# A change to a kernel

A Trainium2 kernel in raw Bass. Each change is traced through the code before it is run; then its result is given, and at the end why.

## The inputs

From the reference program:

~~~python
kernel_name = 'mk_gnn_preln_d2_gnn_r32_376f50'
~~~

The reference program's inputs, by name, type and shape:

~~~text
x: float32 [50000, 128]
src: int32 [25000]
dst: int32 [25000]
edge_attr_64: float32 [25000, 64]
L0_gnn_W_embed: float32 [128, 128]
L0_gnn_a_src: float32 [4, 32]
L0_gnn_a_dst: float32 [4, 32]
L0_gnn_W_lin: float32 [128, 128]
L0_gnn_bias: float32 [128]
L1_gnn_W1: float32 [320, 128]
L1_gnn_b1: float32 [128]
L1_gnn_W2: float32 [128, 128]
L1_gnn_b2: float32 [128]
L1_gnn_Wa: float32 [64, 1]
L1_gnn_ba: float32 [1]
~~~

## The kernel

This version passes the check below. Parts that the changes do not touch are left out, as marked.

~~~python
from contextlib import ExitStack
import concourse.bass as bass
from concourse import mybir
F32 = mybir.dt.float32
BF16 = mybir.dt.bfloat16
I32 = mybir.dt.int32
U8 = mybir.dt.uint8
ALU = mybir.AluOpType
ACT = mybir.ActivationFunctionType
AX_X = mybir.AxisListType.X
P = 128
D = 128
HEADS = 4
HD = D // HEADS
COLS_PER_IT = 4
ROWS = 8
NODES_PER_IT = P * ROWS
SLOPE = 0.2
EPS = 1e-5
BIG = 3.0e38
def gnn_program(nc, x, src, dst, bond, w_embed, a_src, a_dst, w_lin, bias0, w1, b1, w2, b2, wa, ba, out):
    N = x.shape[0]
    E = src.shape[0]
    BOND = bond.shape[1]
    COLS = -(-E // P)
    COLS += -COLS % COLS_PER_IT
    ITS = COLS // COLS_PER_IT
    FULL = E // COLS
    TAIL = E - FULL * COLS
    LAST = FULL
    assert FULL == P - 1 and 0 < TAIL < COLS and ITS % 2 == 1
    assert ITS == -(-N // NODES_PER_IT) and (NODES_PER_IT * ITS - N) % ROWS == 0
    PAD = N + P - 1
    def node0(it):
        return N - NODES_PER_IT if isinstance(it, int) and it == ITS - 1 else NODES_PER_IT * it
    def past(k):
        return not isinstance(k, int) or k > 0
    ROWS_OUT = N + 4 * P
    W = 2 * D
    halves = out.rearrange("n (s d) -> (n s) d", s=2)
    bonds2 = nc.dram_tensor("bond_rows", (2 * P * COLS, BOND), F32, kind="Internal").ap()
    bonds = bonds2[0:P * COLS, :]
    PIECES = 50
    assert E % PIECES == 0 and E // PIECES * BOND % P == 0
    ranked = nc.dram_tensor("ranked_edges", (P * COLS, 2), I32, kind="Internal").ap()
    spill = nc.dram_tensor("base_rows", (P, COLS * D), F32, kind="Internal").ap()
    ctx = ExitStack()
    with ctx:
        def sb(name, shape, dt=F32):
            return ctx.enter_context(nc.sbuf_tensor(name, shape, dt))
        def sem(name):
            return ctx.enter_context(nc.semaphore(name))
        ps = [ctx.enter_context(nc.psum_tensor(f"bank{i}", [P, 512], F32)) for i in range(8)]
        G4 = COLS_PER_IT
        HW = D + HEADS
        H = sb("H", [P, COLS * HW])
        H3 = H[:, :].rearrange("p (j w) -> p j w", w=HW)
        Z = H3[:, :, D:HW]
        BD = sb("BD", [P, COLS * BOND])
        XE = sb("XE", [P, 2, COLS_PER_IT, 2, D])
        XN = sb("XN", [P, 2, ROWS, D])
        R = sb("R", [P, 16, D])
        TS = sb("TS", [P, 2, 512])
        O = sb("O", [P, 2, ROWS, D])
        BS = sb("BS", [P, 2, COLS_PER_IT, D])
# ... lines 66 to 84 left out
        ZD = sb("ZD", [P, COLS, HEADS])
        sx = sb("sx", [P, 4, COLS_PER_IT], I32)
        ident = sb("ident", [P, P])
        ltri = sb("ltri", [P, 2 * P])
        utri = sb("utri", [P, P])
# ... lines 90 to 93 left out
        wls = sb("wls", [P, D + HEADS])
        w1s = sb("w1s", [P, 3, D])
        w2s = BD[:, 12288:12288 + D]
        abr = BD[:, 11776:11776 + 2 * D].rearrange("p (k d) -> p k d", k=2)
# ... lines 98 to 105 left out
        LN = 24
# ... lines 107 to 110 left out
        SPLIT = 112
        CH = 32
        NCH = P // CH
# ... lines 114 to 132 left out
        def col(j):
            return bass.ds(j * HW, D)
        AHEAD = 3
        STOP = ITS + AHEAD
        XA = [t.rearrange("p (g q d) -> p g q d", g=G4, q=4) for t in (Nf, Of, Rw, Xf)]
# ... lines 138 to 140 left out
        def edge(it, g):
            return G4 * (it - AHEAD) + g
        def edge_gathers(pool, it, landed):
            for c in range(G4):
                if it >= AHEAD + 4:
                    pool.wait_ge(out_taken, G4 * (it - 4) + c + 1)
                for s in range(2):
                    pool.indirect_dma_start(XA[it % 4][:, c, SRC - s, :], None, x,
                                            bass.IndirectOffsetOnAxis(gidx[:, edge(it, c), s:s + 1], 0),
                                            bounds_check=None, oob_is_err=False).then_inc(landed[c], 16)
        def load_nodes(sp, it):
            sp.dma_start(XA[it % 4][:, :, 0:2, :].rearrange("p g q d -> p g (q d)"),
                         x[node0(it):node0(it) + NODES_PER_IT, :].rearrange("(p g r) c -> p g (r c)", g=G4, r=2)
                         ).then_inc(ld_xn[it % 4], 16)
# ... lines 155 to 188 left out
        def setup_scalar(act):
# ... lines 190 to 200 left out
            act.dma_start(abr[:, 1, :], a_dst.rearrange("(o h) d -> o (h d)", o=1).to_broadcast([P, D])).then_inc(ld_w, 16)
            act.dma_start(w1s[:, 0, :], w1[0:D, :]).then_inc(ld_w, 16)
            act.dma_start(w1s[:, 1, :], w1[D:2 * D, :]).then_inc(ld_w, 16)
            act.dma_start(w1s[0:BOND, 2, :], w1[2 * D:2 * D + BOND, :]).then_inc(ld_w, 16)
            act.dma_start(w2s[:, :], w2).then_inc(ld_w, 16)
            act.dma_start(wabr[:, :], wa.rearrange("c o -> o c").to_broadcast([P, BOND])).then_inc(ld_w, 16)
# ... lines 207 to 209 left out
        def setup_gpsimd(pool):
            nc.gpsimd.memset(ones, 1.0).then_inc(tri_init, 1)
            pool.wait_ge(tri_init, 1)
            for t, pattern, mult, op in ((ident, [[-1, P]], 1, ALU.is_equal), (ltri[:, P:2 * P], [[-1, P]], 1, ALU.is_gt),
                                         (utri, [[1, P]], -1, ALU.is_gt)):
                nc.gpsimd.affine_select(out=t[:, 0:P], in_=ones, compare_op=op, fill=0.0, base=0,
                                        pattern=pattern, channel_multiplier=mult).then_inc(consts, 1)
            nc.gpsimd.memset(ltri[:, 0:P], 1.0).then_inc(consts, 1)
            nc.gpsimd.iota(spare[:, :], [[2 * P, G4]], base=2 * N + 1, channel_multiplier=2,
                           allow_small_or_imprecise_dtypes=True).then_inc(consts, 1)
            nc.gpsimd.iota(lane, [[1, COLS]], base=0, channel_multiplier=0,
                           allow_small_or_imprecise_dtypes=True).then_inc(lanes_set, 1)
            pool.wait_ge(ix_known, 1)
            edge_gathers(pool, AHEAD, [ld_xe[AHEAD % 4][c] for c in range(G4)])
            pool.wait_ge(order_known, 1)
            with pool.If(pool.value_load(unsorted[0:1, 0:1]) > 0):
# ... lines 226 to 229 left out
                with pool.Fori(0, COLS) as j:
# ... lines 231 to 235 left out
                    pool.indirect_dma_start(ranked, bass.IndirectOffsetOnAxis(rank1[:, 0:1], 0), pair1[:, :], None,
                                            bounds_check=lim, oob_is_err=True).then_inc(ranked_out, 16)
                    pool.indirect_dma_start(bonds, bass.IndirectOffsetOnAxis(rank1[:, 0:1], 0), bond1[:, :], None,
                                            bounds_check=lim, oob_is_err=True).then_inc(ranked_out, 16)
                    pool.wait_ge(ranked_out, 32 * j + 32)
                    pool.sem_inc(rank_go, 1)
# ... lines 242 to 245 left out
        def setup_tensor(pe):
            pe.wait_ge(consts, 4)
            pe.wait_ge(checked, 1)
            nc.tensor.matmul(ps[0][:, 0:1], ltri[:, 0:P], down[:, :], start=True, stop=True).then_inc(summed, 1)
        def setup_vector(dve):
            links = [0]
            def link(ins):
                links[0] += 1
                ins.then_inc(wchain, 1)
                dve.wait_ge(wchain, links[0])
# ... lines 256 to 278 left out
            link(nc.vector.tensor_copy(mid, rest))
            nc.vector.tensor_scalar(brow, high, ident[0:3, 0:1], None, ALU.mult)
            link(nc.vector.tensor_tensor(rest, rest, mid, ALU.subtract))
            link(nc.vector.scalar_tensor_tensor(brow, mid, ident[0:3, 1:2], brow, ALU.mult, ALU.add))
            for layer in range(2):
                c = 3 + layer
                nc.vector.scalar_tensor_tensor(b3[:, layer, 0:c * D].rearrange("p (c d) -> p c d", d=D),
                                               rest[:, layer, :].unsqueeze(1).to_broadcast([3, c, D]), ident[0:3, 2:3],
                                               brow[:, layer, :].unsqueeze(1).to_broadcast([3, c, D]), ALU.mult, ALU.add
                                               ).then_inc(b_parts, 1)
# ... lines 289 to 293 left out
                def chain(ins):
                    chained[0] += 1
                    ins.then_inc(counted, 1)
                    dve.wait_ge(counted, chained[0])
# ... lines 298 to 307 left out
                    def chain_j(ins):
                        n[0] += 1
                        ins.then_inc(counted, 1)
                        dve.wait_ge(counted, per * j + (base + n[0]))
# ... lines 312 to 343 left out
        def mean_of(slot):
            return st3[:, slot, :, 1]
        def spread_of(slot):
            return st3[:, slot, :, 2]
        def stats(tile_ap, t):
            return nc.vector.bn_stats(stc[:, t, :], tile_ap)
        def moments(link, par, lo, hi, done):
            link(nc.vector.tensor_tensor(sm[:, lo:hi], stc[:, lo:hi, 1], stc[:, lo:hi, 4], ALU.subtract))
            nc.vector.tensor_tensor(sa[:, par, lo:hi], stc[:, lo:hi, 1], stc[:, lo:hi, 4], ALU.add)
            nc.vector.tensor_tensor(sc[:, lo:hi], stc[:, lo:hi, 2], stc[:, lo:hi, 5], ALU.add)
            link(nc.vector.tensor_tensor(sm[:, lo:hi], sm[:, lo:hi], sm[:, lo:hi], ALU.mult))
            nc.vector.scalar_tensor_tensor(var[:, par, lo:hi], sm[:, lo:hi], D / 4.0, sc[:, lo:hi], ALU.mult, ALU.add).then_inc(done, 1)
        def scales(link, par, lo, hi, done):
            link(nc.vector.reciprocal(rstd[:, par, lo:hi], std[:, par, lo:hi]))
            nc.vector.scalar_tensor_tensor(nmr[:, par, lo:hi], sa[:, par, lo:hi], -0.5, rstd[:, par, lo:hi],
                                           ALU.mult, ALU.mult).then_inc(done, 1)
        def root(par, lo, hi, done):
            nc.scalar.activation(std[:, par, lo:hi], var[:, par, lo:hi], ACT.Sqrt, bias=epsc[:, 0:1], scale=1.0 / D).then_inc(done, 1)
        def upto(it, last):
            return not isinstance(it, int) or it <= last
# ... lines 364 to 367 left out
        def cols_of(it):
            return bass.ds(it * G4 * D, G4 * D)
        def load_base(sp, it, u):
            sp.dma_start(BS4[u].rearrange("p c d -> p (c d)"), spill[:, cols_of(it)]).then_inc(ld_b[u], 16)
        OT = [BD[:, u * 3072:(u + 1) * 3072].rearrange("p (g w) -> p g w", g=G4) for u in range(4)]
        st_o = [[sem(f"l0_stored{u}{half}") for half in range(2)] for u in range(4)]
        st_b = [sem(f"l0_spilled{u}") for u in range(4)]
        var_ready, std_ready, norm_ready, re_ready, rn_ready = (sem(n) for n in (
            "l0_var", "l0_std", "l0_norm", "l0_edge_rows", "l0_node_rows"))
        t_ready, ts_ready, mm_done, h_taken, out_taken = (sem(n) for n in (
            "l0_transposed", "l0_ts", "l0_products", "l0_h_taken", "l0_out_taken"))
        h1_ready, rows_done = sem("l0_h1"), sem("l0_rows")
        prepared, vchain = sem("l0_prepared"), sem("l0_vchain")
        psT, psA, psB = ps[0:2], ps[2:4], ps[4:8]
        def every4(eng, body):
            for it in range(ITS):
                body(it, it % 4, it // 4)
        def nodes(it):
            return 0 <= it < ITS
        def edges(it):
            return AHEAD <= it < STOP
        def ahead(it):
            return it < ITS
        def rows_turn(it):
            return ITS + (1, 2, 4)[it - ITS]
        def late_turn(it):
            return ITS + (3, 5, 6)[it - ITS]
        def edge_turns(it):
            return it // 4 + (it % 4 >= AHEAD)
        def rows_stored(eng, *slots):
            for u in slots:
                for half in range(2):
                    eng.wait_ge(st_o[u][half], 16 * (ITS // 4 + 2 * (u == (ITS - 1) % 4)))
                eng.wait_ge(st_b[u], 16 * (ITS // 4 + (u == (STOP - 1) % 4)))
        def base_rows(u, g):
            return OT[u][:, g, 0:4 * D].rearrange("p (r s d) -> p r s d", r=2, s=2)[:, :, 1, :]
        def rows_gpsimd(pool):
            for it in range(AHEAD + 1, STOP):
                edge_gathers(pool, it, ld_xe[it % 4])
        def rows_sync(sp, flag):
            def store(it, half):
                u = it % 4
                sp.wait_ge(rows_done, 2 * it + half + 1)
                rows = out[node0(it):node0(it) + NODES_PER_IT, :].rearrange("(p g r) w -> p g (r w)", g=G4, r=2)
                p0 = (NODES_PER_IT * ITS - N) // ROWS if it == ITS - 1 else 0
                for lo, hi in ((p0, 32), (32, P)) if p0 else ((0, P),):
                    sp.dma_start(rows[lo:hi, 2 * half:2 * half + 2, :], OT[u][lo:hi, 2 * half:2 * half + 2, 0:4 * D]
                                 ).then_inc(st_o[u][half], 16)
            for it in range(STOP):
                u = it % 4
                if nodes(it - 3):
# ... lines 419 to 433 left out
            for u in range(4):
                sp.wait_ge(st_b[u], 16 * (ITS // 4 + (u == (STOP - 1) % 4)))
            for half in range(2):
                sp.wait_ge(st_o[1][half], 16 * (ITS // 4))
            for n in range(4):
                load_base(sp, n, n)
        def rows_vector(dve):
            links = [0]
            def link(ins):
                links[0] += 1
                ins.then_inc(prepared, 1)
                dve.wait_ge(prepared, links[0])
# ... lines 446 to 458 left out
            def measure_rows(it, g):
                dve.wait_ge(out_taken, G4 * it + g + 1)
                return nc.vector.bn_stats(st[:, (it + 3) % 4, 8 + g, :], base_rows(it % 4, g).rearrange("p r d -> p d r"))
            def center_src(it):
                u = it % 4
                nc.vector.tensor_tensor(XA[u][:, :, SRC, :], XA[u][:, :, SRC, :],
                                        mean_of(u)[:, SRC:16:4].unsqueeze(2).to_broadcast([P, G4, D]), ALU.subtract)
            def scale_dst(it, g):
                u, t = it % 4, 4 * g + DST
                nc.vector.tensor_scalar(OT[u][:, g, 4 * D:5 * D], XA[u][:, g, DST, :], rstd[:, u, t:t + 1], nmr[:, u, t:t + 1],
                                        ALU.mult, ALU.add).then_inc(re_ready, 1)
            def scales(u, lo, hi, turn):
                dve.wait_ge(std_ready, turn)
                nc.vector.reciprocal(rstd[:, u, lo:hi], std[:, u, lo:hi]).then_inc(vchain, 1)
                dve.wait_ge(vchain, turn)
                nc.vector.scalar_tensor_tensor(nmr[:, u, lo:hi], mean_of(u)[:, lo:hi], -1.0, rstd[:, u, lo:hi],
                                               ALU.mult, ALU.mult).then_inc(norm_ready, 1)
            def source_scales(it):
                nc.vector.tensor_copy(rsrc[:, edge(it, 0):edge(it, G4)], rstd[:, it % 4, SRC:16:4])
# ... lines 478 to 491 left out
            def add_rows(it, half):
                dve.wait_ge(h1_ready, 2 * it + half + 1)
                rows = OT[it % 4][:, 2 * half:2 * half + 2, 0:4 * D].rearrange("p g (r s d) -> p g r s d", r=2, s=2)
                nc.vector.tensor_tensor(rows[:, :, :, 1, :], rows[:, :, :, 1, :], rows[:, :, :, 0, :], ALU.add).then_inc(rows_done, 1)
            far = float(2 ** 20)
            e, off, hends = BD[:, 9760:9760 + COLS], BD[:, 9956:9956 + COLS], BD[:, 10240:10240 + COLS]
            def edge_ends():
                nc.vector.tensor_scalar(hmask[:, :], key0[:, :], key0[:, 0:1], None, ALU.is_equal)
                link(nc.vector.tensor_tensor(same[:, 1:COLS], key0[:, 1:COLS], key0[:, 0:COLS - 1], ALU.is_equal))
                nc.vector.tensor_scalar(e[:, 0:COLS - 1], nsame[:, 0:COLS - 1], -1.0, 1.0, ALU.mult, ALU.add)
                link(nc.vector.tensor_scalar(e[:, COLS - 1:COLS], key0[:, COLS - 1:COLS], nextf[:, 0:1], None, ALU.not_equal))
                link(nc.vector.tensor_tensor(hends, e, hmask[:, :], ALU.mult))
            def scatter_rows():
                nc.vector.tensor_reduce(hashead[:, :], hends, AX_X, ALU.add)
                link(nc.vector.tensor_tensor(emask[:, :], e, hends, ALU.subtract))
                nc.vector.tensor_scalar(nextf[:, :], hashead[:, :], -far, far, ALU.mult, ALU.add)
                link(nc.vector.tensor_scalar(off, emask[:, :], -far, far, ALU.mult, ALU.add))
                nc.vector.tensor_tensor(sidx[:, :], off, key0[:, :], ALU.add)
                link(nc.vector.tensor_tensor(hidx[:, :], nextf[:, :], key0[:, 0:1], ALU.add))
                nc.vector.tensor_scalar(key1[:, :], key1[:, :], 2.0, 1.0, ALU.mult, ALU.add)
            def logit_weights():
                dve.wait_ge(ld_w, 16 * 11)
                for k, res in ((0, wes[:, D:D + HEADS]), (1, wls[:, D:D + HEADS])):
                    prod = BD[:, 10752 + k * D:10752 + (k + 1) * D]
                    link(nc.vector.tensor_tensor(prod, wes[:, 0:D], abr[:, k, :], ALU.mult))
                    link(nc.vector.tensor_reduce(res, prod.rearrange("p (h d) -> p h d", h=HEADS), AX_X, ALU.add))
            def end_masks():
                nc.vector.tensor_scalar(breaks[:, :], same_all, -1.0, BIG, ALU.add, ALU.mult)
                link(nc.vector.tensor_scalar(hend[:, :], nsame, -1.0, 1.0, ALU.mult, ALU.add))
                nc.vector.tensor_tensor(hend[:, 0:COLS - 1], hend[:, 0:COLS - 1], hmask[:, 0:COLS - 1], ALU.mult)
                link(nc.vector.tensor_tensor(hend[:, COLS - 1:COLS], hmask[:, COLS - 1:COLS], hashead[:, :], ALU.mult))
            rs4 = rsrc.unsqueeze(2).to_broadcast([P, COLS, HEADS])
            MOST = COLS - 2 * G4
            def scaled_logits(lo, hi):
                dve.wait_ge(h_taken, hi)
                return nc.vector.tensor_tensor(Z[:, lo:hi, :], Z[:, lo:hi, :], rs4[:, lo:hi, :], ALU.mult)
            def summed_logits(lo, hi):
                return nc.vector.tensor_tensor(Z[:, lo:hi, :], Z[:, lo:hi, :], ZD[:, lo:hi, :], ALU.add)
            def leaky_logits(lo, hi):
                return nc.vector.scalar_tensor_tensor(Z[:, lo:hi, :], Z[:, lo:hi, :], SLOPE, Z[:, lo:hi, :], ALU.mult, ALU.max)
            def running_max(h, lo, hi):
                first = run[:, lo - 1:lo, h] if lo else -BIG
                return nc.vector.tensor_tensor_scan(run[:, lo:hi, h], pen[:, lo:hi], Z[:, lo:hi, h], first, ALU.add, ALU.max)
            PIECE = 4 * G4
# ... lines 536 to 538 left out
            def logits(it, step):
                for k, (lo, hi) in enumerate(pieces):
                    late = k == len(pieces) - 1
                    if not late and it != (hi - 1) // G4 + AHEAD + 2 + step or late and it != STOP - 1:
                        continue
                    dve.wait_ge(prepared, waiting[0])
# ... lines 545 to 556 left out
            def body(it):
# ... lines 558 to 567 left out
                if ahead(it + 1):
                    scales((it + 1) % 4, 0, LN if nodes(it - 2) else 16, it + 2)
                    if edges(it + 1):
                        source_scales(it + 1)
                elif it + 1 == ITS:
                    scales(ITS % 4, 16, LN, rows_turn(ITS))
                if ahead(it + 2):
# ... lines 575 to 630 left out
            measure(2, 0, 2)
            for it in range(STOP):
                body(it)
            take(STOP - 1, G4 - 1)
            dve.wait_ge(h_taken, COLS)
            link(scaled_logits(MOST, COLS))
# ... lines 637 to 646 left out
                hs = slice(2 * n, 2 * n + 2)
                nc.vector.tensor_tensor(Z[:, :, hs], Z[:, :, hs], run[:, :, hs], ALU.subtract).then_inc(s_shift, 1)
            for h in range(HEADS):
                dve.wait_ge(s_exp, 1 + h // 2)
                if h % 2 == 0:
                    dve.wait_ge(s_shift, 1 + h // 2)
                last = nc.vector.tensor_tensor_scan(run[:, :, h], same, Z[:, :, h], 0.0, ALU.mult, ALU.add)
            link(last)
            for h in range(HEADS):
                last = nc.vector.tensor_tensor_scan(run[:, ::-1, h], nsame[:, ::-1], run[:, ::-1, h], 0.0, ALU.mult, ALU.max)
            link(last)
        def rows_scalar(act):
            def take_h(it, g):
                act.wait_ge(mm_done, G4 * it + g + 1)
                nc.scalar.copy(H3[:, edge(it, g):edge(it, g) + 1, :], psA[g % 2][:, 0:HW].unsqueeze(1)).then_inc(h_taken, 1)
            def root(u, lo, hi, turn):
                act.wait_ge(var_ready, turn)
                nc.scalar.activation(std[:, u, lo:hi], spread_of(u)[:, lo:hi], ACT.Sqrt, bias=epsc[:, 0:1],
                                     scale=1.0 / D).then_inc(std_ready, 1)
            def scale_nodes(it, g):
                u = it % 4
                if g % 2 == 0 and nodes(it - 4):
                    act.wait_ge(st_o[u][g // 2], 16 * (it // 4))
                for r in range(2):
                    t = 4 * g + r
                    last = nc.scalar.activation(OT[u][:, g, 2 * r * D:(2 * r + 1) * D], XA[u][:, g, r, :], ACT.Identity,
                                                bias=nmr[:, u, t:t + 1], scale=rstd[:, u, t:t + 1])
                last.then_inc(rn_ready, 1)
            def normal_rows(it, g):
                u, slot = it % 4, (it + 3) % 4
                for r in range(2):
                    t = 16 + 2 * g + r
                    w = 2 * r * D
                    last = nc.scalar.activation(OT[u][:, g, w:w + D], OT[u][:, g, w + D:w + 2 * D], ACT.Relu,
                                                bias=nmr[:, slot, t:t + 1], scale=rstd[:, slot, t:t + 1])
                if g % 2:
                    last.then_inc(h1_ready, 1)
            def body(it):
                for g in range(G4):
                    act.wait_ge(t_ready, G4 * it + g + 1)
                    if G4 * it + g >= 2:
                        act.wait_ge(mm_done, G4 * it + g - 1)
                    lo, hi = 0 if nodes(it) else 2 * D, 4 * D if edges(it) else 2 * D
                    nc.scalar.activation(TS[:, g % 2, lo:hi], psT[g % 2][:, lo:hi], ACT.Relu).then_inc(ts_ready, 1)
                    if g == 0 and edges(it - 1):
                        take_h(it - 1, G4 - 1)
                    if g and edges(it):
                        take_h(it, g - 1)
                    if g < 2 and nodes(it):
                        scale_nodes(it, g + 2)
                    if g >= 2 and nodes(it + 1):
                        scale_nodes(it + 1, g - 2)
                    if g == 0 and it + 1 < STOP:
                        act.wait_ge(norm_ready, it + 2 if ahead(it + 1) else rows_turn(it + 1))
                    if nodes(it - 2):
                        normal_rows(it - 2, g)
                    if g == 3 and ahead(it + 2):
                        root((it + 2) % 4, 0, LN if nodes(it - 1) else 16, it + 3)
                    if g == 3 and it + 2 == ITS:
                        root(ITS % 4, 16, LN, rows_turn(ITS))
                    if g == 1 and edges(it + 1) and not ahead(it + 1):
                        if nodes(it - 1):
                            root((it + 2) % 4, 16, LN, rows_turn(it + 2))
                        root((it + 1) % 4, 0, 16, late_turn(it + 1))
            for n in range(2):
                root(n, 0, 16, n + 1)
            act.wait_ge(norm_ready, 1)
            scale_nodes(0, 0)
            scale_nodes(0, 1)
            for it in range(STOP):
                if it == 2:
                    act.wait_ge(dummy_rows, 16 * 4)
                    act.wait_ge(bond_tail, 16)
                body(it)
            take_h(STOP - 1, G4 - 1)
            nc.scalar.activation(std[:, 0, 0:1], epsc[:, :], ACT.Exp)
            for n in range(2):
                hs = slice(2 * n, 2 * n + 2)
                act.wait_ge(s_shift, n + 1)
                nc.scalar.activation(Z[:, :, hs], Z[:, :, hs], ACT.Exp).then_inc(s_exp, 1)
        def rows_tensor(pe):
            def flip(it, g):
                u = it % 4
                if edges(it):
                    pe.wait_ge(re_ready, edge(it, g) + 1)
                if nodes(it):
                    pe.wait_ge(rn_ready, G4 * it + g + 1)
                if G4 * it + g >= 2:
                    pe.wait_ge(ts_ready, G4 * it + g - 1)
                rows = (OT[u][:, g, 0:D], OT[u][:, g, 2 * D:3 * D], OT[u][:, g, 4 * D:5 * D], XA[u][:, g, SRC, :])
                for q in range(0 if nodes(it) else 2, 4 if edges(it) else 2):
                    last = nc.tensor.transpose(psT[g % 2][:, q * D:(q + 1) * D], rows[q], ident[:, :])
                last.then_inc(t_ready, 1)
            def product(it, g):
                a, b, t = psA[g % 2], psB[g], TS[:, g % 2, :]
                if it:
                    pe.wait_ge(out_taken, G4 * it + g - 3)
                if edges(it) and edge(it, g) >= 2:
                    pe.wait_ge(h_taken, edge(it, g) - 1)
                lo, hi = 0 if nodes(it) else 2 * D, 3 * D + HEADS if edges(it) else 2 * D
                nc.tensor.matmul(b[:, lo:hi], on3[:, :], b3[:, 0, lo:hi], start=True, stop=False, skip_group_check=True)
                pe.wait_ge(ts_ready, G4 * it + g + 1)
                if edges(it):
                    nc.tensor.matmul(a[:, 0:D + HEADS], t[:, SRC * D:(SRC + 1) * D], wes[:, :], start=True, stop=True, skip_group_check=True)
                if nodes(it):
                    for r in range(2):
                        last = nc.tensor.matmul(b[:, r * D:(r + 1) * D], t[:, r * D:(r + 1) * D], wls[:, 0:D],
                                                start=False, stop=r == 1 and not edges(it), skip_group_check=True)
                if edges(it):
                    last = nc.tensor.matmul(b[:, 2 * D:3 * D + HEADS], t[:, DST * D:(DST + 1) * D], wls[:, :],
                                            start=False, stop=True, skip_group_check=True)
                last.then_inc(mm_done, 1)
            flip(0, 0)
            pe.wait_ge(ld_w, 16 * 11)
            pe.wait_ge(b_parts, 1)
            for it in range(STOP):
                for g in range(G4):
                    if g < G4 - 1:
                        flip(it, g + 1)
                    elif it + 1 < STOP:
                        flip(it + 1, 0)
                    product(it, g)
        RO4 = [BD[:, a:a + 1024].rearrange("p (c w) -> p c w", w=W) for a in (3072, 0, 1024, 2048)]
        HR, TAILROW = BD[:, 8192:8448], BD[:, 8448:8576]
        DG = [BD[:, 8704 + u * 512:9216 + u * 512].rearrange("p (c q) -> p c q", q=P) for u in range(4)]
        TW, JOIN = BD[:, 10752:10752 + HW], BD[:, 10884:10884 + D]
        rec = BD[:, 11012:11076].rearrange("p (n c h) -> p n c h", n=4, h=HEADS)
        small = BD[:, 11076:11108].rearrange("p (n h) -> p n h", h=HEADS)
        tot, drop = small[:, 0:2, :], small[:, 2:4, :]
        w_head, w_tail, denom = small[:, 4, :], TW[:, D:HW], small[:, 5, :]
        m_h, m_t = (Nf[:, 512 + n * 256:768 + n * 256] for n in range(2))
        p_h, p_t = (Nf[:, 1024 + n * 256:1280 + n * 256] for n in range(2))
        carry_mask, tail_mask = Nf[:, 1536:1664], Nf[:, 1664:1792]
        work = Xf.rearrange("p (s h q) -> p s h q", s=2, q=256)
        sc_done = [sem(f"sc_done{u}") for u in range(4)]
        st_h = [sem(f"sc_kept{u}") for u in range(4)]
        (sc_x1, sc_var, sc_std, sc_norm, sc_h1, sc_rows, sc_chain, sc_carry, sc_heads, sc_tail, sc_tailrow) = (
            sem("sc_" + n) for n in ("x1", "var", "std", "norm", "h1", "rows", "chain", "carry", "heads",
                                     "tail", "tail_row"))
        sc_diag, sc_dgo, sc_picked, sc_keys, sc_ends, sc_drop, sc_weights, sc_masks, sc_tailw = (sem("sc_" + n) for n in (
            "diagonals", "diag_go", "picked", "keys", "ends", "drop", "weights", "masks", "tail_weighed"))
        sc_lgo = sem("sc_load_go")
        sc_gathers = sem("sc_gather_indices")
        FETCH = 4
        BC4 = [BD[:, 6144 + u * 256:6400 + u * 256] for u in range(4)]
        ld_c = [sem(f"ms_bonds{u}") for u in range(4)]
        def blk(it):
            return it * -1 + (ITS - 1)
        def load_bonds(sp, it, u):
            sp.dma_start(BC4[u], bonds.rearrange("(p j) c -> p (j c)", j=COLS)[:, bass.ds(blk(it) * (G4 * BOND), G4 * BOND)]
                         ).then_inc(ld_c[u], 16)
        def sums_sync(sp):
            def body(it, u, k):
                sp.wait_ge(sc_h1, it + 1)
                sp.wait_ge(sc_picked, it + 1)
                sp.sem_inc(sc_lgo, 1)
                if upto(it, ITS - 2):
                    sp.wait_ge(sc_x1, it + 2)
                else:
                    sp.wait_ge(sc_tailw, 1)
                sp.dma_start(H3[:, bass.ds(it * G4, G4), 0:D], RO4[u][:, :, 0:D]).then_inc(st_h[u], 16)
                if upto(it, ITS - 5):
                    load_base(sp, it + 4, u)
            every4(sp, body)
            sp.wait_ge(sc_rows, ITS + 1)
            sp.wait_ge(sc_gathers, 2)
            with nc.allow_non_contiguous_dma(reason="one index per partition"):
                for k in range(len(ROWED)):
                    sp.dma_start(srow[:, k * P:(k + 1) * P], ocol[:, k:k + 1]).then_inc(ld_srow, 16)
            sp.wait_ge(bond_rows, 16 * PIECES)
            sp.wait_ge(bond_tail, 16)
            for n in range(4):
                load_bonds(sp, n, n)
        def sums_vector(dve):
            PRE = 3
            STEPS = 10
            extra = [0]
            def mark(ins):
                ins.then_inc(sc_chain, 1)
            def body(it, u, k):
                before = past(k) or u
                base = PRE + STEPS * it + extra[0]
                more = upto(it, ITS - 2)
                def need(n):
                    dve.wait_ge(sc_chain, base + n)
                par, prev = u % 2, 1 - u % 2
                at = bass.ds(it * G4, G4)
                hv = H3[:, at, 0:D]
                pv = Z[:, at, :].unsqueeze(3).to_broadcast([P, G4, HEADS, HD])
                h3 = hv.rearrange("p c (h d) -> p c h d", d=HD)
                after = bass.ds(it * G4 + G4, G4)
                def step(c):
                    j = it * G4 + c
                    left_of = col(j if isinstance(it, int) and j == 0 else j - 1)
                    mark(nc.vector.scalar_tensor_tensor(H[:, col(j)], H[:, left_of], same[:, bass.ds(j, 1)], H[:, col(j)],
                                                        ALU.mult, ALU.add))
                need(0)
                mark(nc.vector.tensor_tensor(h3, h3, pv, ALU.mult))
                if before:
                    dve.wait_ge(sc_std, it)
                    mark(nc.vector.reciprocal(rstd[:, prev, 0:G4], std[:, prev, 0:G4]))
                else:
                    mark(nc.vector.memset(rstd[:, prev, 0:G4], 0.0))
# ... lines 850 to 907 left out
                def link(ins):
                    n[0] += 1
                    ins.then_inc(sc_chain, 1)
                    dve.wait_ge(sc_chain, n[0])
# ... lines 912 to 933 left out
            def weights():
                dve.wait_ge(sc_weights, 1)
                nc.vector.tensor_tensor(w_head, drop[:, 0, :], run[:, 0, :], ALU.mult)
                mark(nc.vector.tensor_tensor(w_tail, drop[:, 1, :], run[:, COLS - 1, :], ALU.mult))
                extra[0] += 1
# ... lines 939 to 947 left out
            def link(ins):
                n[0] += 1
                ins.then_inc(sc_chain, 1)
                dve.wait_ge(sc_chain, n[0])
            heads3 = "p (h d) -> p h d"
            def per_head(v):
                return v.unsqueeze(2).to_broadcast([P, HEADS, HD])
# ... lines 955 to 984 left out
        def sums_tensor(pe):
            pe.wait_ge(ts_ready, G4 * STOP)
            pe.wait_ge(h_taken, G4 * ITS)
            pe.wait_ge(s_shift, 2)
            for q in range(2):
                last = nc.tensor.transpose(ps[0][:, q * P:(q + 1) * P], key0[:, q * (COLS - 1):q * (COLS - 1) + 1].to_broadcast([P, P]),
                                           ident[:, :])
            last.then_inc(sc_keys, 1)
            for q in range(2):
                for h in range(HEADS):
                    last = nc.tensor.transpose(ps[1 + q][:, h * P:(h + 1) * P], edge_max[:, q, h:h + 1].to_broadcast([P, P]),
                                               ident[:, :])
            last.then_inc(sc_ends, 1)
            def body(it, u, k):
                pe.wait_ge(sc_diag, it + 1)
                pe.wait_ge(sc_x1, it + 1)
                for c in range(G4):
                    first = isinstance(it, int) and it == 0 and c == 0
                    final = isinstance(it, int) and it == ITS - 1 and c == G4 - 1
                    nc.tensor.matmul(ps[6][:, 0:D], DG[u][:, c, :], BS4[u][:, c, :], start=first, stop=final, skip_group_check=True)
                    last = nc.tensor.matmul(ps[5][:, 0:D], DG[u][:, c, :], H[:, col(it * G4 + c)], start=first, stop=final,
                                            skip_group_check=True)
                last.then_inc(sc_picked, 1)
            every4(pe, body)
            pe.wait_ge(sc_tailw, 1)
            nc.tensor.matmul(ps[7][:, 0:HW], carry_mask, TW, start=True, stop=True).then_inc(sc_carry, 1)
            pe.wait_ge(sc_h1, ITS + 1)
            nc.tensor.matmul(ps[7][:, 0:D], tail_mask, HR[:, 0:D], start=True, stop=True).then_inc(sc_tail, 1)
        def sums_scalar(act):
            def root(par, lo, hi, spread):
                nc.scalar.activation(std[:, par, lo:hi], spread, ACT.Sqrt, bias=epsc[:, 0:1], scale=1.0 / D).then_inc(sc_std, 1)
            def diagonals(it, u):
                act.sem_inc(sc_dgo, 1)
                for c in range(G4):
                    last = nc.scalar.activation(DG[u][:, c, :], ident[:, :], ACT.Copy, scale=hend[:, bass.ds(it * G4 + c, 1)])
                last.then_inc(sc_diag, 1)
            def body(it, u, k):
# ... lines 1022 to 1048 left out
            def body(it, u, k):
                pool.wait_ge(sc_rows, it + 1)
                for c in range(G4):
                    pool.indirect_dma_start(out, bass.IndirectOffsetOnAxis(sidx[:, it * G4 + c:it * G4 + c + 1], 0), RO4[u][:, c, :], None,
                                            bounds_check=lim, oob_is_err=False).then_inc(sc_done[u], 16)
# ... lines 1054 to 1062 left out
        HS, BT, HID, MS = (Nf[:, n * 512:(n + 1) * 512] for n in range(4))
        S2 = [O[:, u, :, :].rearrange("p r d -> p (r d)") for u in range(2)]
        UPD = [BS[:, u, :, :].rearrange("p c d -> p (c d)") for u in range(2)] + [TS[:, u, :] for u in range(2)]
# ... lines 1066 to 1068 left out
        HDST = Rw[:, 1280:1280 + G4 * D]
        WIDE = 1
        DOUBLED = 16
        SPREAD = ITS - 3
# ... lines 1073 to 1075 left out
        (ms_keys, ms_bond, ms_flip, ms_hs, ms_bt, ms_hid, ms_hidr, ms_msg, ms_scaled, ms_sum, ms_upd, ms_sgo,
         ms_sx, ms_chain, ms_col, ms_zb, ms_bw, ms_fill, ms_hd, ms_flipd, ms_add) = (sem("ms_" + n) for n in (
            "keys", "bond", "flip", "hs", "bt", "hid", "hidr", "msg", "scaled", "sum", "upd", "sgo",
            "sx", "chain", "col", "zb", "bw", "filled", "hd", "flipped_dst", "add"))
        ms_lgo = sem("ms_load_go")
        ROWED = range(5, ITS - 2, 5)
        LANE = G4 - 1
        SPAN = ROWED.step
        LOADED = 32
        ROWB = 4 * D
# ... lines 1086 to 1091 left out
        def by_rows(it, c):
            return it in ROWED and c == LANE
        def gathered(it):
            return 16 * sum(not by_rows(n, c) for n in range(it % 4, it + 1, 4) for c in range(G4))
        bK, (bB, bS, bH, bM, bU, bD) = ps[0:2], ps[2:8]
        def messages_sync(sp):
            regs = []
            def fetch_rows(it):
                for k, n in enumerate(ROWED):
# ... lines 1101 to 1105 left out
                    for r in range(P * turn // SPAN, P * (turn + 1) // SPAN):
                        if r % LOADED == 0:
                            regs[:] = [sp.alloc_register(f"row{k}_{r + n}") for n in range(LOADED)]
                            sp.load(regs, srow[:, k * P + r:k * P + r + LOADED])
                        at = sp.snap(regs[r % LOADED], donate=True, min_val=0, max_val=2 * (N - 1) * ROWB)
                        sp.dma_start(XR2[k % 2][r:r + 1, :].bitcast(U8), flat[:, bass.ds(at, ROWB)]).then_inc(ld_r[k % 2], 16)
            sp.wait_ge(ld_srow, 16 * len(ROWED))
# ... lines 1113 to 1115 left out
            def body(it, u, k):
                if upto(it, ITS - 5):
                    sp.wait_ge(ms_bond, it + 1)
                    sp.wait_ge(ms_zb, it + 1)
                    sp.sem_inc(ms_lgo, 1)
                    load_bonds(sp, it + 4, u)
                fetch_rows(it)
# ... lines 1123 to 1125 left out
        def messages_gpsimd(pool):
            def fetch(it, c):
                u, j = it % 4, blk(it) * G4 + c
                pool.indirect_dma_start(XS4[u][:, c, :], None, halves, bass.IndirectOffsetOnAxis(gidx[:, j, 0:1], 0),
                                        bounds_check=None, oob_is_err=False).then_inc(ld_s[u], 16)
            def body(it, u, k):
# ... lines 1132 to 1135 left out
                for part in parts:
# ... lines 1137 to 1139 left out
                    for c in part:
                        pool.indirect_dma_start(halves, bass.IndirectOffsetOnAxis(sx[:, (u + 1) % 4, c:c + 1], 0),
                                                UPD[u][:, c * D:(c + 1) * D], None,
                                                bounds_check=None, oob_is_err=True, compute_op=ALU.add).then_inc(ms_add, 16)
                    for n in range(lo + part[0], min(hi, lo + part[-1] + 1)):
                        if by_rows(n // G4, n % G4):
# ... lines 1146 to 1154 left out
        def messages_vector(dve):
            FILLS = 5
            STEPS = FILLS + 3
            def fill(it, u, base):
                n = [0]
                def mark(ins):
                    n[0] += 1
                    ins.then_inc(ms_chain, 1)
                    return base + n[0]
# ... lines 1164 to 1185 left out
            def weigh(it, u, k, base):
                dve.wait_ge(ld_c[u], 16 * (k + 1))
                nc.vector.tensor_tensor(bprod.rearrange("p (c b) -> p c b", b=BOND), BC4[u].rearrange("p (c b) -> p c b", b=BOND),
                                        wabr[:, :].unsqueeze(1).to_broadcast([P, G4, BOND]), ALU.mult).then_inc(ms_chain, 1)
                dve.wait_ge(ms_chain, base + FILLS)
                if not isinstance(it, int) or it > 1:
                    dve.wait_ge(ms_bw, it - 1)
                nc.vector.tensor_reduce(zbc[:, u % 2, :], bprod.rearrange("p (c b) -> p c b", b=BOND), AX_X, ALU.add).then_inc(ms_zb, 1)
            def prepare(it, u, k, base):
                fill(it, u, base)
                weigh(it, u, k, base)
            def wide_keys(it, u):
                for c in range(G4):
                    kc = key1[:, bass.ds(blk(it) * G4 + c, 1)]
                    w = (1 + c) * P
                    nc.vector.tensor_scalar(S4[it % 2][:, c * G4 * P:(c + 1) * G4 * P], bK[u % 2][:, :], kc, None, ALU.is_equal)
                    nc.vector.scalar_tensor_tensor(junk4[:, c * w // 2:c * w // 2 + w], bK[u % 2][:, 0:w], kc, upto4[:, G4 * P - w:],
                                                   ALU.is_equal, ALU.mult, accum_out=cnt[:, c:c + 1])
            def pair_keys(it, u):
                for c in range(G4):
                    kc = key1[:, bass.ds(blk(it) * G4 + c, 1)]
                    p0 = c // 2 * 2 * P
                    nc.vector.tensor_scalar(S2[u % 2][:, c * 2 * P:(c + 1) * 2 * P], bK[u % 2][:, p0:p0 + 2 * P], kc, None, ALU.is_equal)
                    w = (1 + c % 2) * P
                    j0 = c // 2 * 3 * P + c % 2 * P
                    nc.vector.scalar_tensor_tensor(junk[:, j0:j0 + w], bK[u % 2][:, p0:p0 + w], kc, ltri[:, 2 * P - w:2 * P],
                                                   ALU.is_equal, ALU.mult, accum_out=cnt[:, c:c + 1])
            def match(it, u, early, reused, base):
                n = [0]
                def link(ins):
                    n[0] += 1
                    ins.then_inc(ms_chain, 1)
                    dve.wait_ge(ms_chain, base + n[0])
# ... lines 1219 to 1257 left out
            nc.vector.tensor_copy(upto4[:, 2 * P:4 * P], ltri[:, :])
            match(0, 0, True, False, 3 * FILLS)
            every4(dve, body)
        def messages_scalar(act):
            def columns(it):
                nc.scalar.copy(kcol, key1[:, bass.ds(blk(it) * G4, G4)]).then_inc(ms_col, 1)
            def weight(it, par):
                act.wait_ge(ms_zb, it + 1)
                nc.scalar.activation(bwc[:, par, :], zbc[:, par, :], ACT.Sigmoid, bias=babr[:, 0:1]).then_inc(ms_bw, 1)
            def take_bond(it):
                act.wait_ge(ms_bond, it + 1)
                if past(it):
                    act.wait_ge(ms_hid, it)
                nc.scalar.copy(BT[0:BOND, :], bB[0:BOND, :]).then_inc(ms_bt, 1)
            def take_src(it):
                act.wait_ge(ms_flip, it + 1)
                if past(it):
                    act.wait_ge(ms_hid, it)
                nc.scalar.copy(HS, bS[:, :]).then_inc(ms_hs, 1)
            def take_dst(it):
                act.wait_ge(ms_flipd, it + 1)
                if past(it):
                    act.wait_ge(ms_hid, it)
                nc.scalar.copy(HDST, bD[:, :]).then_inc(ms_hd, 1)
            def take_hidden(it):
                act.wait_ge(ms_hid, it + 1)
                if past(it):
                    act.wait_ge(ms_msg, it)
                nc.scalar.activation(HID, bH[:, :], ACT.Relu, bias=b1c[:, 0:1]).then_inc(ms_hidr, 1)
            def take_sums(it, u, k):
                act.wait_ge(ms_sum, it + 1)
                if past(k):
                    act.wait_ge(ms_add, 16 * G4 * (it - 3))
                nc.scalar.copy(UPD[u], bU[:, :]).then_inc(ms_upd, 1)
# ... lines 1292 to 1325 left out
        def messages_tensor(pe):
            def keys(it, u, k):
# ... lines 1328 to 1333 left out
                for c in range(G4):
                    last = nc.tensor.transpose(bK[u % 2][:, c * D:(c + 1) * D], kcol[:, c:c + 1].to_broadcast([P, P]), ident[:, :])
                last.then_inc(ms_keys, 1)
                for c in range(G4):
                    last = nc.tensor.transpose(bB[0:BOND, c * D:(c + 1) * D], BC4[u % 4][:, c * BOND:(c + 1) * BOND], ident[:, :])
                last.then_inc(ms_bond, 1)
            def flip_dst(it, u):
                pe.wait_ge(ms_fill, it + 1)
                if past(it):
                    pe.wait_ge(ms_hd, it)
                for c in range(G4):
                    last = nc.tensor.transpose(bD[:, c * D:(c + 1) * D], XD2[u % 2][:, c * D:(c + 1) * D], ident[:, :])
                last.then_inc(ms_flipd, 1)
            def flip(it, u, k):
                pe.wait_ge(ld_s[u % 4], gathered(it))
                if past(it):
                    pe.wait_ge(ms_hs, it)
                for c in range(G4):
                    rows = XS4[u % 4][:, c, :]
                    if by_rows(it, c):
                        n = ROWED.index(it)
                        pe.wait_ge(ld_r[n % 2], 16 * P * (n // 2 + 1))
                        rows = XR2[n % 2]
                    last = nc.tensor.transpose(bS[:, c * D:(c + 1) * D], rows, ident[:, :])
                last.then_inc(ms_flip, 1)
            def hidden_known(it):
                if past(it):
                    pe.wait_ge(ms_hidr, it)
                pe.wait_ge(ms_hd, it + 1)
                nc.tensor.matmul(bH[:, :], w1s[:, 1, :], HDST, start=True, stop=False)
                pe.wait_ge(ms_bt, it + 1)
                nc.tensor.matmul(bH[:, :], w1s[0:BOND, 2, :], BT[0:BOND, :], start=False, stop=False)
            def hidden_src(it):
                pe.wait_ge(ms_hs, it + 1)
                nc.tensor.matmul(bH[:, :], w1s[:, 0, :], HS, start=False, stop=True).then_inc(ms_hid, 1)
            def messages(it):
                if past(it):
                    pe.wait_ge(ms_scaled, it)
                nc.tensor.matmul(bM[:, :], on3[:, :], b3[:, 1, :], start=True, stop=False, skip_group_check=True)
                pe.wait_ge(ms_hidr, it + 1)
                for c in range(G4):
                    last = nc.tensor.matmul(bM[:, c * D:(c + 1) * D], HID[:, c * D:(c + 1) * D], w2s[:, :],
                                            start=False, stop=(c == G4 - 1), skip_group_check=True)
                last.then_inc(ms_msg, 1)
            def body(it, u, k):
# ... lines 1379 to 1383 left out
                if it == 0:
                    flip_dst(1, 1)
                    flip(1, 1, 0)
                if it == 0 or isinstance(it, int) and it == ITS - 2:
                    hidden_known(it + 1)
# ... lines 1389 to 1391 left out
                if it == ITS - 3:
                    keys(it + 2, u + 2, k + (u >= 2))
                    flip_dst(it + 2, u)
                    sums(it + 1, (u + 1) % 4, k + (u == 3))
                    flip(it + 2, u + 2, k + (u >= 2))
                if upto(it, ITS - 4):
                    k2 = k + (u >= 2)
                    flip_dst(it + 2, u)
                    flip(it + 2, u + 2, k2)
                    keys(it + 2, u + 2, k2)
            def sums(it, u, k):
# ... lines 1403 to 1407 left out
                for c in range(G4):
                    for b in range(G4) if wide else (c // 2 * 2, c // 2 * 2 + 1):
                        hot = S4[it % 2][:, (G4 * b + c) * P:(G4 * b + c + 1) * P] if wide else \
                            S2[u % 2][:, (2 * b + c % 2) * P:(2 * b + c % 2 + 1) * P]
                        last = nc.tensor.matmul(bU[:, c * D:(c + 1) * D], hot, MS[:, b * D:(b + 1) * D],
                                                start=(b == 0 if wide else b % 2 == 0), stop=(b == G4 - 1 if wide else b % 2 == 1),
                                                skip_group_check=True)
                last.then_inc(ms_sum, 1)
            keys(0, 0, 0)
            flip_dst(0, 0)
            hidden_known(0)
            keys(1, 1, 0)
            flip(0, 0, 0)
            hidden_src(0)
            messages(0)
            every4(pe, body)
        with nc.Block() as block:
            @block.sync
            def _(sp):
                rows_sync(sp, setup_sync(sp))
                sums_sync(sp)
                messages_sync(sp)
            @block.scalar
            def _(act):
                setup_scalar(act)
                rows_scalar(act)
                sums_scalar(act)
                messages_scalar(act)
            @block.gpsimd
            def _(pool):
                setup_gpsimd(pool)
                rows_gpsimd(pool)
                sums_gpsimd(pool)
                messages_gpsimd(pool)
            @block.tensor
            def _(pe):
                setup_tensor(pe)
                rows_tensor(pe)
                sums_tensor(pe)
                messages_tensor(pe)
            @block.vector
            def _(dve):
                setup_vector(dve)
                rows_vector(dve)
                sums_vector(dve)
                messages_vector(dve)
_INS = ['x', 'src', 'dst', 'edge_attr_64', 'L0_gnn_W_embed', 'L0_gnn_a_src', 'L0_gnn_a_dst', 'L0_gnn_W_lin', 'L0_gnn_bias',
        'L1_gnn_W1', 'L1_gnn_b1', 'L1_gnn_W2', 'L1_gnn_b2', 'L1_gnn_Wa', 'L1_gnn_ba']
def kernel(**inputs):
# ... lines 1457 to 1462 left out
    for name in _INS:
        a = _np.ascontiguousarray(inputs[name])
        arrays[f"in_{name}_dram"] = a
        args.append(nc.dram_tensor(f"in_{name}_dram", a.shape, _mybir.dt.from_np(a.dtype), kind="ExternalInput").ap())
    n = inputs["x"].shape[0]
    args.append(nc.dram_tensor("out_0_dram", (n + 512, 256), _mybir.dt.float32, kind="ExternalOutput").ap())
# ... lines 1469 to 1472 left out
~~~

## The check

Each version is built for the chip and then run in the instruction-level simulator with its race detector on. The run must end, and the outputs must be finite and agree with the reference within bounds. A version can fail by a data race, a semaphore race, a deadlock, NaN or inf, wrong values, a read of memory that it has not written, or a refusal by the build. The simulator fills memory that was never written with NaN and refuses most reads of bytes that still belong to an earlier tile.

## Change 1, to the kernel above

~~~diff
--- before.py
+++ after.py
@@ -724,15 +724,18 @@
                 hs = slice(2 * n, 2 * n + 2)
                 act.wait_ge(s_shift, n + 1)
                 nc.scalar.activation(Z[:, :, hs], Z[:, :, hs], ACT.Exp).then_inc(s_exp, 1)
+        UNREAD = {(ITS + 1, 0): 3, (ITS + 1, 1): 1, (ITS + 1, 2): 1, (ITS + 1, 3): 1, (ITS + 2, 0): 1}
         def rows_tensor(pe):
             def flip(it, g):
                 u = it % 4
+                if G4 * it + g >= 2:
+                    pe.wait_ge(ts_ready, G4 * it + g - 1)
+                for _ in range(UNREAD.get((it, g), 0)):
+                    nc.tensor.matmul(psT[g % 2][:, 0:3 * D], ident[:, :], w1s[:, :, :].rearrange("p k d -> p (k d)"), start=True, stop=True)
                 if edges(it):
                     pe.wait_ge(re_ready, edge(it, g) + 1)
                 if nodes(it):
                     pe.wait_ge(rn_ready, G4 * it + g + 1)
-                if G4 * it + g >= 2:
-                    pe.wait_ge(ts_ready, G4 * it + g - 1)
                 rows = (OT[u][:, g, 0:D], OT[u][:, g, 2 * D:3 * D], OT[u][:, g, 4 * D:5 * D], XA[u][:, g, SRC, :])
                 for q in range(0 if nodes(it) else 2, 4 if edges(it) else 2):
                     last = nc.tensor.transpose(psT[g % 2][:, q * D:(q + 1) * D], rows[q], ident[:, :])
@@ -763,9 +766,11 @@
                 for g in range(G4):
                     if g < G4 - 1:
                         flip(it, g + 1)
-                    elif it + 1 < STOP:
+                    elif it < ITS:
                         flip(it + 1, 0)
                     product(it, g)
+                    if g == G4 - 1 and ITS <= it < STOP - 1:
+                        flip(it + 1, 0)
         RO4 = [BD[:, a:a + 1024].rearrange("p (c w) -> p c w", w=W) for a in (3072, 0, 1024, 2048)]
         HR, TAILROW = BD[:, 8192:8448], BD[:, 8448:8576]
         DG = [BD[:, 8704 + u * 512:9216 + u * 512].rearrange("p (c q) -> p c q", q=P) for u in range(4)]
~~~

### Trace

1. Hunk one adds the dict `UNREAD`, keyed by turns ITS+1 and ITS+2. In `flip` it moves the `ts_ready` wait first, then adds matmuls into `psT[g % 2][:, 0:3 * D]` (ps[0] or ps[1]) from `ident` and all of `w1s`. The waits on `re_ready` and `rn_ready` now follow. Hunk two makes `flip(it + 1, 0)` come after `product(it, 3)` for it = ITS and ITS+1; earlier turns keep the old place.

2. Flip calls by hand, with STOP = ITS+3. For it = 0, g = 3 calls flip(1, 0) before the product. For it = ITS-1, `it < ITS` holds, so flip(ITS, 0) comes before the product. For it = ITS, product(ITS, 3) then flip(ITS+1, 0). For it = ITS+1, the same, giving flip(ITS+2, 0). For it = ITS+2 neither branch fires. Each flip occurs once and in order, so `t_ready` still ends at G4*STOP.

3. Can the later flip starve the product before it? product(ITS, 3) waits `ts_ready` 4*ITS+4, `h_taken` edge(ITS,3)-1 and `out_taken` 4*ITS. ScalarE reaches the ts increment for (ITS, 3) from `t_ready` 4*ITS+4, which flip(ITS, 3) supplied, and from `mm_done` 4*ITS+2, from product(ITS, 1). The needed `h_taken` comes from take_h(ITS, 1), issued at g = 2. None needs flip(ITS+1, 0). ScalarE then waits for `t_ready` 4*(ITS+1)+1, which arrives after the product. VectorE's part of the turn is partly left out (`body`, `take`), but the product only comes earlier relative to the flip, so its `mm_done` is not delayed. No cycle shows.

4. Does swapping the waits inside `flip` change what is protected? The transposes still stand after all three waits. `ts_ready` for the tile two before needs only products and flips already issued, so asking for it first adds no cycle.

5. Do the new matmuls collide in PSUM? In flip(ITS+1, 0) the bank is ps[0]; its last reader is the ScalarE activation of tile 4*(ITS+1)-2. The wait `ts_ready >= 4*(ITS+1)-1` covers that activation, since each one adds 1 on completion. For (ITS+1, 1) the bank is ps[1] and the same wait, now `ts_ready >= 4*(ITS+1)`, closes it. TensorE matmuls start and complete in program order by the Trainium skill's TensorE page, so the following transposes overwrite last. The width of 384 fp32 is 1536 bytes, within one 2 KiB bank.

6. Are the junk columns read? On these turns `nodes(it)` is false, so the transposes write 2D:4D and ScalarE reads `lo = 2 * D` to 4D. Columns 0:2D stay junk and unread; columns 2D:3D are replaced. `sums_tensor` later transposes over ps[0] 0:2P after `ts_ready` G4*STOP. Values bound for the output are not altered by this path.

7. Operands: `ident` is ordered by `consts`. `w1s` is loaded on `ld_w`, and PE waits `16 * 11` before its loop; some DMAs of that semaphore lie in left-out lines, and no later `ld_w` wait is printed for `w1s`. Both are fp32 with K = 128, M = 128 and N = 384, and the rearrange is contiguous. Legal.

8. Which bytes of `w1s` are written? The loads are `w1s[:, 0, :]` and `w1s[:, 1, :]` on 128 partitions, then `w1s[0:BOND, 2, :]`. BOND follows from `BC4` slices of 256 columns that hold G4*BOND, so BOND is 64. Partitions 64 to 127 of plane 2 have no printed writer. The only printed read of plane 2 before the change is `w1s[0:BOND, 2, :]` in `hidden_known`, which needs no fill there.

9. The new moving operand is `w1s[:, :, :]`, 128 partitions by 384 columns, with no restriction to BOND. Columns 256 to 383 on partitions 64 to 127 are therefore read unwritten. `w1s` is its own `sb` tensor, so no other printed tensor fills them. `setup_scalar` and `setup_vector` are partly left out and could hold a fill; nothing printed needs one. The contraction spans all partitions, so NaN there enters every product of columns 2D:3D. The overwrite from step 6 removes it from the result, but the read has already happened.

10. Weighing: order, counts, banks and queue moves close. What remains is the read of the unwritten lower half of `w1s` plane 2, first met at flip(ITS+1, 0) on every schedule. The forecast is a refused read of never-written memory, with NaN along the way as the nearest alternative and a hidden fill as the way to pass.

Verdict before the run: it reads memory that it has not written, or goes out of bounds (chance of passing: 21 in 100).

### Result

The version read memory that it had not written, or went out of bounds.

~~~text
RuntimeError: Attempt to read data for sbuf tensor w1s (id: 35) accessed memory that's partially uninitialized
~~~

## Trying a fix

Steps 8 and 9 found it: the tensor `w1s` (id 35) in the message is their moving operand, and "partially uninitialized" fits partitions 64 to 127 of plane 2. Restricting both operands to `0:BOND` supplies only loaded bytes and keeps the 384 columns and the `UNREAD` counts.

~~~diff
--- before.py
+++ after.py
@@ -732,5 +732,5 @@
                     pe.wait_ge(ts_ready, G4 * it + g - 1)
                 for _ in range(UNREAD.get((it, g), 0)):
-                    nc.tensor.matmul(psT[g % 2][:, 0:3 * D], ident[:, :], w1s[:, :, :].rearrange("p k d -> p (k d)"), start=True, stop=True)
+                    nc.tensor.matmul(psT[g % 2][:, 0:3 * D], ident[0:BOND, :], w1s[0:BOND, :, :].rearrange("p k d -> p (k d)"), start=True, stop=True)
                 if edges(it):
                     pe.wait_ge(re_ready, edge(it, g) + 1)
~~~

All three planes are loaded on partitions `0:BOND`, so the read meets no unwritten byte. The contraction becomes 64 rows, as in `hidden_known`, and the output still covers 128 partitions and 384 columns of one bank. No semaphore count or space changes. What could remain is a load that the `ld_w` wait does not cover, or an ordering fault in the moved flips that the refused read hid; both look unlikely. Chance of passing: 90 in 100.

The patched version passed the check.

The run confirms that every byte the filler matmuls read on partitions `0:BOND` is loaded, and that the early `ts_ready` wait and the late flips run with them without a deadlock or race. The patch cures the read at its source. It gives up half the contraction: 64 rows of the array instead of 128. The moved waits and late flips were not tested alone, and the patched version was not run on a chip.

## Why change 1 failed

The rule that decides comes from the check: a plain matmul's read of never-written memory stops the run, even if the product is discarded. Before the change, the only printed read of plane 2 was limited to `0:BOND` in `hidden_known`, matching its load.

On a chip (not run) only the checker likely objects. On these turns the transposes rewrite 2D:4D, the same call that already replaces older tiles' data there, and ScalarE reads only that range. Stale bits or NaN in columns 2D:3D would be replaced first, since the TensorE page of the Trainium skill states that matmuls complete in program order.

The trace in hindsight. The forecast before the run was right. Steps 8 and 9 decided it: one listed the writers of each plane of `w1s`, the other compared them with the unrestricted new operand. Step 9 left open a fill in the omitted lines of `setup_scalar` or `setup_vector`; the message rules out a complete one. Step 3 rested partly on the omitted VectorE `body`, and step 7 on unseen `ld_w` loads. The patched version passes with the moved waits and late flips kept, so in the simulator they neither deadlock nor race.

To carry over. When an instruction, a filler matmul included, reads an existing tensor, compare the operand's full partition and column range with every earlier write to it, loads and fills alike; under this check a plane written only on `0:BOND` is not readable by a plain matmul on all 128 partitions, even if the product is thrown away.
